# A change to a kernel

A Trainium2 kernel in raw Bass. Each change is traced through the code before it is run; then its result is given, and at the end why.

## The inputs

The reference program's inputs, by name, type and shape:

~~~text
L0_attn_x: float32 [2, 1024, 512]
L0_attn_wq: float32 [512, 4096]
L0_attn_wk: float32 [512, 1024]
L0_attn_wv: float32 [512, 1024]
L0_attn_wo: float32 [4096, 512]
L0_ffn_w12: float32 [1024, 512]
L0_ffn_b12: float32 [1024]
L0_ffn_w3: float32 [512, 512]
L0_ffn_b3: float32 [512]
L0_c: float32 [2, 512]
L0_wmod: float32 [512, 3072]
~~~

## The kernel

This version passes the check below. Parts that the changes do not touch are left out, as marked.

~~~python
from contextlib import ExitStack
import concourse.bass as bass
from concourse import mybir
P = 128
F32 = mybir.dt.float32
F32R = mybir.dt.float32r
U8 = mybir.dt.uint8
ALU = mybir.AluOpType
ACT = mybir.ActivationFunctionType
AX = mybir.AxisListType
EPS = 1e-5
MIN_GATE = 0.25
LOWEST = -3.4028234663852886e38
class Frame:
# ... lines 15 to 19 left out
    def wait(self, sem, per, k):
        if self.regs is None:
            if per * self.s + k > 0:
                self.eng.wait_ge(sem, per * self.s + k)
# ... lines 24 to 28 left out
        self.eng.wait_ge(sem, reg)
# ... lines 30 to 35 left out
def adaln_block(nc, x, wq, wk, wv, wo, w12, b12, w3, b3, cond, wmod, cos, sin, x1_spill, out):
    B, SEQ, D = x.shape
    DH = cos.shape[0]
    NKV = wk.shape[1] // DH
    G = wq.shape[1] // DH // NKV
    M = w3.shape[0]
    KT = D // P
    NT = SEQ // P
# ... lines 44 to 48 left out
    with ExitStack() as ctx:
        def sb(name, shape, dt):
            return ctx.enter_context(nc.sbuf_tensor(name, shape, dt))
        def sem(name):
            return ctx.enter_context(nc.semaphore(name))
# ... lines 54 to 60 left out
        wp = sb("wp", [P, 2, 6, 512], F32R)
# ... lines 62 to 66 left out
        bc = sbr("bc", [P, 3, B, D], F32)
        st = sb("st", [P, 5, 512], F32)
# ... lines 69 to 82 left out
        half = sb("half", [P, 1], F32)
        stat = sb("stat", [P, 2, 6], F32)
        hstat = sb("hstat", [P, 6], F32)
        hmv = sb("hmv", [P, 4], F32)
        mv = sb("mv", [P, 2, 4], F32)
        mx = sb("mx", [P, 2, G], F32)
        nb = sb("nb", [P, 2, G], F32)
        sums = sb("sums", [P, 2, G], F32)
        rs = sb("rs", [P, 2, G], F32)
        wm = [over(f"wm{i}", r, o, [P, KT, 512], F32) for i, (r, o) in enumerate(
            [("qT0", 0), ("qT0", 8192), ("y", 0), ("qT1", 0), ("qT1", 8192), ("y", 8192)])]
        grow = over("grow", "oT", 0, [B, 2, D], F32)
        crow = over("crow", "pT", 0, [B, 2, D], F32)
        gmag = over("gmag", "pm", 0, [B, D], F32)
        sel = over("sel", "xh", 0, [B, B, P], F32)
        c8 = over("c8", "pm", 7168, [B * KT, P], F32)
        hx = over("hx", "bc", 4096, [P, D], F32)
        hm = over("hm", "bc", 6144, [P, D], F32)
        hs = over("hs", "bc", 8192, [P, 2, KT, P], F32R)
        h_dram = [nc.dram_tensor(f"h_dram{i}", (P, 2, KT, SEQ), F32, kind="Internal").ap() for i in range(B)]
        g_dram = nc.dram_tensor("g_dram", (1, 2 * B * D), F32, kind="Internal").ap()
        x1a = over("x1a", "tab", 0, [P, CH, D], F32)
        x1b = over("x1b", "pm", 0, [P, CH, D], F32)
        pS = ctx.enter_context(nc.psum_tensor("pS", [P, 1024], F32))
        pTr, pAv, pOp, pXx, pP0, pP1 = (ctx.enter_context(nc.psum_tensor(n, [P, 512], F32))
                                        for n in ("pTr", "pAv", "pOp", "pXx", "pP0", "pP1"))
        pP = [pP0, pP1]
        s_const, s_tab, s_b3, s_c = sem("s_const"), sem("s_tab"), sem("s_b3"), sem("s_c")
        s_wm = [sem(f"s_wm{i}") for i in range(6)]
        s_cT, s_cact, s_cdve, s_row, s_rowc, s_mod, s_modT, s_gdve, s_gate, s_bc = (sem(n) for n in (
            "s_cT", "s_cact", "s_cdve", "s_row", "s_rowc", "s_mod", "s_modT", "s_gdve", "s_gate", "s_bc"))
        (u_scores, u_fill, u_merge, u_max, u_nbias, u_exp, u_rsum, u_norm, u_trans, u_phi, u_plo, u_mask, u_av,
         u_ohi, u_olo, u_op, u_y) = (sem(n) for n in (
             "u_scores", "u_fill", "u_merge", "u_max", "u_nbias", "u_exp", "u_rsum", "u_norm", "u_trans", "u_phi",
             "u_plo", "u_mask", "u_av", "u_ohi", "u_olo", "u_op", "u_y"))
        j_pe, j_act, j_done = sem("j_pe"), sem("j_act"), sem("j_done")
        v_turn, v_half = sem("v_turn"), sem("v_half")
        r_cos, r_sin, r_sum, r_hi = sem("r_cos"), sem("r_sin"), sem("r_sum"), sem("r_hi")
        w_in = [sem(f"w_in{i}") for i in range(5)]
        w_hi, w_lo = sem("w_hi"), sem("w_lo")
        x_in = [sem(f"x_in{i}") for i in range(2)]
        l_stat, l_var, l_rstd, l_norm, l_hi = (sem(n) for n in ("l_stat", "l_var", "l_rstd", "l_norm", "l_hi"))
        h_in, h_stat, h_var, h_rstd, h_norm, h_tr, h_act, h_hi, h_lo, h_store = (sem(n) for n in (
            "h_in", "h_stat", "h_var", "h_rstd", "h_norm", "h_tr", "h_act", "h_hi", "h_lo", "h_store"))
        h_ld = [sem(f"h_ld{i}") for i in range(2)]
        g_in = sem("g_in")
# ... lines 129 to 136 stand in the diff
        gate_banks = [pAv[:], pOp[:], pXx[:], pAv[:]]
        def window(a, hp):
            return 512 * a + 256 * hp
        def halves(first, step, width):
            return bass.AP(pS, first, [[1024, P], [512 + step, 2], [256, 2], [1, width]])
        def blocks(q, part):
            return q[:, part].rearrange("p h q -> p (h q)").rearrange("p (t h q) -> p t h q", t=2 * CH, h=G)
        block = ctx.enter_context(nc.Block())
        SLOT = {"K": 0, "Q0": 1, "Q1": 2, "Q2": 3, "Q3": 4, "V": 5}
        JOBS_OF_U = [("K", "Q0"), ("Q1",), ("Q2", "Q3"), ("V",)]
        PER_J, PER_U, PER_W, PER_R, PER_V = 12, NT, 10, 10, 2
        JB = 14
        def batch_of(s0):
            return s0 // NKV
        LN0, LN_TILES = 14, 8
        FFN_JOB = JB + PER_J * STEPS - 6
        xseq = [("ln", t) for t in range(NT)] + [("fin", t) for t in range(B * NT)]
        xpos = {e: i for i, e in enumerate(xseq)}
        def x_arrived(eng, e):
            i = xpos[e]
            eng.wait_ge(x_in[i % 2], 16 * (i // 2 + 1))
        def ln_job(L):
            if L < 4:
                return L
            if L < 8:
                return 6 + L
            return FFN_JOB + 12 + L - NT
        def ln_src(L):
            if L < NT:
                return xin[:, xpos[("ln", L)] % 2, :]
            return x1_tile(L)
        def x1_tile(t):
            if t < 4:
                return x1a[:, t, :]
            if t < 8:
                return x1b[:, t - 4, :]
            return y[:, t - 8, :]
        def ln_dst(L, part):
            if L < NT:
                return hT[:, part, :, L * P:(L + 1) * P]
            return qT[(L // 4) % 2][:, part, :, (L % 4) * P:(L % 4 + 1) * P]
        def weight_pieces(u):
            if u == 2:
                return [(6 + h, (wos[:, 0, h], wos[:, 1, h])) for h in range(G)]
            slots = {3: (0, 1, 2), 4: (3, 4), 5: (5,)}[u]
            return [(10 + i, (wp[:, 0, i, :], wp[:, 1, i, :])) for i in slots]
        @block.tensor
        def _(pe):
            def mm3(o, hi_l, lo_l, hi_r, lo_r, start, stop):
                nc.tensor.matmul(o, hi_l, hi_r, start=start, stop=False, skip_group_check=True)
                nc.tensor.matmul(o, hi_l, lo_r, start=False, stop=False, skip_group_check=True)
                return nc.tensor.matmul(o, lo_l, hi_r, start=False, stop=stop, skip_group_check=True)
            def trans(f, u):
# ... lines 190 to 192 left out
                for i in range(G):
                    last = nc.tensor.transpose(
                        pTr[:].rearrange("p (h a q) -> p a h q", h=G, a=2)[:, i // 2, 2 * (i % 2):2 * (i % 2) + 2, :],
                        pr[:, u % 2, i, :], ident[:].rearrange("p (h q) -> p h q", h=2))
                last.then_inc(u_trans, 1)
            def scores(f, u, b):
# ... lines 199 to 202 left out
                for a in range(2):
                    lo = 0 if t else P - 64 * a
                    ks = slice(t * P - P + 64 * a + lo, t * P + 64 * a + 64)
                    for hp in range(2):
# ... lines 207 to 209 left out
                        last = mm3(pS[:, at + lo:at + 192], q_hi, q_lo, kv[:, 0, 0, ks], kv[:, 1, 0, ks], True, True)
                last.then_inc(u_scores, 1)
            def p_times_v(f, u, b):
# ... lines 213 to 215 left out
                for own in ((1, 0) if t else (0,)):
                    tt = t - own
                    v_hi, v_lo = (kv[:, i, 1, tt * P:(tt + 1) * P] for i in range(2))
                    last = mm3(pAv[:], v_hi, v_lo, pm[:, own, 0].rearrange("p h q -> p (h q)"),
                               pm[:, own, 1].rearrange("p h q -> p (h q)"), own == 1 or t == 0, own == 0)
                last.then_inc(u_av, 1)
            def out_proj(f, u):
# ... lines 223 to 225 left out
                for h in range(G):
                    last = mm3(pOp[:], oT[:, 0, h], oT[:, 1, h], wos[:, 0, h], wos[:, 1, h], h == 0, h == G - 1)
                last.then_inc(u_op, 1)
# ... lines 229 to 234 left out
            def project(f, name, ch, j, w, r=None):
# ... lines 236 to 239 left out
                for k in range(KT):
                    last = mm3(o[:], wp[:, 0, i, k * P:(k + 1) * P], wp[:, 1, i, k * P:(k + 1) * P],
                               hT[:, 0, k, ch * CT:(ch + 1) * CT], hT[:, 1, k, ch * CT:(ch + 1) * CT],
                               k == 0, k == KT - 1)
                last.then_inc(j_pe, 1)
            def turn_v(f, j):
                f.wait(j_act, PER_J, j + 1)
                f.wait(j_done, PER_J, j - 5)
                for t in range(CH):
                    last = nc.tensor.transpose(pXx[:, t * P:(t + 1) * P], rB[:, j % 3, t * P:(t + 1) * P], ident[:])
                last.then_inc(v_turn, 1)
            def ln_transpose(L):
# ... lines 252 to 255 left out
                for k in range(KT):
                    last = nc.tensor.transpose(pP[j % 2][:, k * P:(k + 1) * P], xh[:, L % 2, k * P:(k + 1) * P],
                                               ident[:])
                last.then_inc(j_pe, 1)
            def weight_transpose(i):
                j = FFN_JOB + i
                W = 10 * STEPS + i
                bank_free(Frame(pe, 0), 0, j)
                pe.wait_ge(w_in[W % 5], 16 * (W // 5 + 1))
                for k in range(KT):
                    last = nc.tensor.transpose(pP[j % 2][:, k * P:(k + 1) * P], st[:, W % 5, k * P:(k + 1) * P],
                                               ident[:])
                last.then_inc(j_pe, 1)
            def side_transpose(f):
                f.wait(h_norm, 1, 1)
                f.wait(j_done, PER_J, JB + 6)
                for k in range(KT):
                    last = nc.tensor.transpose(pXx[:, k * P:(k + 1) * P], hx[:, k * P:(k + 1) * P], ident[:])
                last.then_inc(h_tr, 1)
# ... lines 275 to 302 left out
            def mod_row(r):
# ... lines 304 to 307 left out
                for k in range(KT):
                    last = nc.tensor.matmul(row_banks[r], csil[:, k, :], wm[w][:, k, :],
                                            start=(k == 0), stop=(k == KT - 1))
                last.then_inc(s_row, 1)
            def mod_columns(kind, copied):
                for i in range(2):
                    pe.wait_ge(s_rowc, copied + i)
                    for k in range(KT):
                        at = 8 * (kind + i) + 2 * k
                        last = nc.tensor.transpose(pXx[:, at:at + B], crow[:, i, k * P:(k + 1) * P], ident[0:B, 0:B])
                last.then_inc(s_mod, 1)
            pe.wait_ge(s_const, 5)
            pe.wait_ge(s_c, 16)
            nc.tensor.transpose(pXx[:, 0:B * KT], c8[:], ident[0:B * KT, 0:B * KT]).then_inc(s_cT, 1)
# ... lines 322 to 375 left out
                        unit_step(f, u, b, lambda: slot_jobs(f, u, b), lambda: slot_late(f, u, b))
                f = Frame(pe, s0 + NKV - 1)
                for u in range(2, NT):
                    def jobs():
                        if b == 0 or u < CH:
                            if u == CH:
                                pe.wait_ge(h_ld[0], 16)
                            slot_jobs(f, u, b)
                        else:
                            for i in (0, 1):
                                weight_pair(u, i)
                    def late():
                        if b == 0 or u < CH:
                            slot_late(f, u, b)
                        else:
                            for i in (2, 3):
                                weight_pair(u, i)
                            if u == 5:
                                side_transpose(f)
                    unit_step(f, u, b, jobs, late)
            def ff_up(i, between=lambda: None):
                c, mp = i // 4, i % 4
                if mp == 0 and c < 2:
                    pe.wait_ge(h_ld[c], 32 + 16 * c)
                elif mp == 0:
                    pe.wait_ge(j_done, ln_job(4 * c + 3) + 1)
                if i >= 2:
                    pe.wait_ge(f_silu, i - 1)
                    pe.wait_ge(f_x4, i - 1)
                banks = [pS[:, 0:512], pS[:, 512:1024]] if i % 2 == 0 else [pTr[:], pAv[:]]
                q = qT[c % 2]
                for part in range(2):
                    m = mp + 4 * part
                    for k in range(KT):
                        last = mm3(banks[part], hT[:, 0, k, m * P:(m + 1) * P], hT[:, 1, k, m * P:(m + 1) * P],
                                   q[:, 0, k, :], q[:, 1, k, :], k == 0, k == KT - 1)
                    if part == 0:
                        between()
                last.then_inc(f_pe, 1)
            def x4_of(c):
                return wos if c % 2 == 0 else kv[:].rearrange("p i a (m t) -> p i (a m) t", m=2)
            def ff_down(i):
                c, t = i // 4, i % 4
                pe.wait_ge(f_lo, 4 * c + 4)
                if i >= 2:
                    pe.wait_ge(f_gated, i - 1)
                elif i == 0:
# ... lines 423 to 432 stand in the diff
            trans(fl, -1)
            pe.wait_ge(u_exp, PER_U * STEPS)
            ff_up(0)
            out_proj(fl, -2)
            p_times_v(fl, -1, 1)
            def last_unit():
                out_proj(fl, -1)
                pe.wait_ge(u_olo, PER_U * STEPS)
            pe.wait_ge(u_plo, PER_U * STEPS)
            ff_up(1, last_unit)
            ff_up(2)
            ff_up(3)
            for i in range(4, 16):
                if i < 12:
                    ln_transpose(4 + i)
                ff_up(i)
                ff_down(i - 4)
            for i in range(12, 16):
                ff_down(i)
        @block.scalar
        def _(act):
            def split_weight(f, dst, W, slot):
                f.wait(w_in[slot], 32, 16 * (W // 5 + 1))
                nc.scalar.copy(dst, st[:, slot, :]).then_inc(w_hi, 1)
            def result_hi(f, u):
                f.wait(u_av, PER_U, u + 1)
                nc.scalar.copy(oT[:, 0].rearrange("p h q -> p (h q)"), pAv[:]).then_inc(u_ohi, 1)
            def p_hi(f, u):
                f.wait(u_trans, PER_U, u + 1)
                f.wait(u_mask, PER_U, u)
                nc.scalar.copy(pT[:, 0].rearrange("p h q -> p (h q)"), pTr[:]).then_inc(u_phi, 1)
            def exps(f, u):
                f.wait(u_nbias, PER_U, u + 1)
                f.wait(u_trans, PER_U, u - 1)
                for i in range(G):
                    at = window(i // 2, i % 2) + 64 * (i // 2)
                    last = nc.scalar.activation(pr[:, u % 2, i, :], pS[:, at:at + P], ACT.Exp,
                                                bias=nb[:, u % 2, i:i + 1], scale=SCALE,
                                                accum_out=sums[:, u % 2, i:i + 1])
                last.then_inc(u_exp, 1)
            def swap(f, j):
                f.wait(j_pe, PER_J, j + 1)
                f.wait(j_done, PER_J, j - 2)
                r = j % 3
                nc.scalar.copy(rB[0:64, r, :], pP[j % 2][64:128, :])
# ... lines 478 to 490 left out
            def v_hi(f, ch, v):
                f.wait(v_turn, PER_V, v)
                nc.scalar.copy(kv[:, 0, 1, ch * CT:(ch + 1) * CT], pXx[:]).then_inc(v_half, 1)
# ... lines 494 to 511 left out
            def ln_act(L):
# ... lines 513 to 517 left out
                for k in range(KT):
                    last = nc.scalar.activation(rA[:, j % 3, k * P:(k + 1) * P], pP[j % 2][:, k * P:(k + 1) * P],
                                                ACT.Identity, bias=modT[:, kind, k, b:b + 1],
                                                scale=modT[:, kind + 1, k, b:b + 1])
                last.then_inc(j_act, 1)
# ... lines 523 to 526 left out
            def weight_tr_act(i):
                j = FFN_JOB + i
                act.wait_ge(j_pe, j + 1)
                dst = hT[:, 0, :, i * P:(i + 1) * P] if i < 8 else wp[:, 0, 0:4, (i - 8) * P:(i - 7) * P]
                last = nc.scalar.copy(dst, pP[j % 2][:].rearrange("p (k t) -> p k t", k=KT))
                last.then_inc(j_act, 1)
            def side_act(f, b):
# ... lines 534 to 536 left out
                for k in range(KT):
                    last = nc.scalar.activation(hm[:, k * P:(k + 1) * P], pXx[:, k * P:(k + 1) * P], ACT.Identity,
                                                bias=modT[:, kind, k, of:of + 1], scale=modT[:, kind + 1, k, of:of + 1])
                last.then_inc(h_act, 1)
# ... lines 541 to 564 left out
            nc.scalar.activation(cT[:, 0].rearrange("p b k -> p (b k)"), pXx[:, 0:B * KT], ACT.Exp, scale=-1.0
# ... lines 566 to 569 left out
            def gate_copies(pair):
                for i in (2 * pair, 2 * pair + 1):
                    act.wait_ge(s_gate, i + 1)
                    nc.scalar.copy(bc[:, i // 2, i % 2, :], gate_banks[i]).then_inc(s_bc, 1)
# ... lines 574 to 576 left out
            split_weight(f0, wp[:, 0, 0, :], 0, 0)
# ... lines 578 to 580 left out
            for k in range(1, 6):
                split_weight(f0, wp[:, 0, k, :], k, k % 5)
# ... lines 583 to 599 left out
            for b in range(B):
# ... lines 601 to 605 left out
                    jobs_act(f, u, b)
                for u in range(2):
                    unit_step(f, u, b, lambda: first_jobs(u), prev=s0 > 0 or u > 0, prev2=s0 > 0)
                if b == 0:
                    act.wait_ge(s_bc, 6)
                    act.dma_start(g_dram, bc[0:1, 1:3].rearrange("a g b d -> a (g b d)")).then_inc(h_store, 16)
                else:
                    act.wait_ge(s_modT, 2)
                with nc.scalar.Fori(s0, s0 + NKV - 1) as s:
                    f = Frame(act, s, regs, s0)
                    for u in range(2, NT + 2):
                        unit_step(f, u, b, lambda: jobs_act(f, u, b, js=u // NT))
                        if u == 6:
                            side_act(f, b)
                f = Frame(act, s0 + NKV - 1)
                for u in range(2, NT):
                    def jobs():
                        if b == 0 or u < CH:
                            jobs_act(f, u, b)
                        elif u < NT - 1:
                            weight_tr_act(4 * (u - CH)), weight_tr_act(4 * (u - CH) + 1)
                    unit_step(f, u, b, jobs, split=b == 0)
                    if u == 6:
                        side_act(f, b)
                    if b == 1 and CH <= u < NT - 1:
                        weight_tr_act(4 * (u - CH) + 2), weight_tr_act(4 * (u - CH) + 3)
            fl = Frame(act, STEPS)
            result_hi(fl, -2)
            p_hi(fl, -1)
            result_hi(fl, -1)
            def ff_act(i):
                c, mp = i // 4, i % 4
                act.wait_ge(f_pe, i + 1)
                if i >= 2:
                    act.wait_ge(f_x4, i - 1)
                bank = pS[:, 0:512] if i % 2 == 0 else pTr[:]
                nc.scalar.activation(pr[:, i % 2].rearrange("p h q -> p (h q)"), bank, ACT.Silu,
                                     bias=b12T[:, mp:mp + 1]).then_inc(f_silu, 1)
                act.wait_ge(f_x4, i + 1)
                if c >= 2 and mp == 0:
                    act.wait_ge(f_out, 4 * (c - 1))
                if c == 0 and mp == 0:
                    act.wait_ge(u_op, PER_U * STEPS)
                x4 = wos if c % 2 == 0 else kv[:].rearrange("p i a (m t) -> p i (a m) t", m=2)
                nc.scalar.copy(x4[:, 0, mp, :], rB[:, i % 3, :]).then_inc(f_hi, 1)
            for i in range(16):
# ... lines 652 to 657 stand in the diff
                f.wait(u_ohi, PER_U, u + 1)
                nc.vector.tensor_tensor(oT[:, 1].rearrange("p h q -> p (h q)"), pAv[:],
                                        oT[:, 0].rearrange("p h q -> p (h q)"), ALU.subtract).then_inc(u_olo, 1)
            def p_lo(f, u):
                f.wait(u_phi, PER_U, u + 1)
                nc.vector.tensor_tensor(pT[:, 1].rearrange("p h q -> p (h q)"), pTr[:],
                                        pT[:, 0].rearrange("p h q -> p (h q)"), ALU.subtract).then_inc(u_plo, 1)
            def merge(f, u):
                f.wait(u_scores, PER_U, u + 1)
                f.stand()
                if u % NT == 0:
                    nc.vector.memset(pS[:, 0:512].rearrange("p (h k) -> p h k", h=2)[:, :, 0:P], LOWEST)
                    nc.vector.memset(pS[:, 512:1024].rearrange("p (h k) -> p h k", h=2)[:, :, 0:64], LOWEST
                                     ).then_inc(u_fill, 1)
                    f.wait(u_fill, 1, u // NT + 1)
                    f.stand()
                nc.vector.copy_predicated(halves(0, P, 64), swapped[:].unsqueeze(2).to_broadcast([P, 2, 2, 64]),
                                          halves(P, -P, 64)).then_inc(u_merge, 1)
                f.wait(u_merge, PER_U, u + 1)
                nc.vector.tensor_reduce(mx[:, u % 2, :].rearrange("p (a h) -> p a h", a=2), halves(0, 64, P),
                                        AX.X, ALU.max, negate=True).then_inc(u_max, 1)
                f.wait(u_max, PER_U, u + 1)
                nc.vector.tensor_scalar(nb[:, u % 2, :], mx[:, u % 2, :], SCALE, None, ALU.mult
                                        ).then_inc(u_nbias, 1)
            def recip(f, u):
                f.wait(u_exp, PER_U, u + 1)
                nc.vector.reciprocal(rs[:, u % 2, :], sums[:, u % 2, :]).then_inc(u_rsum, 1)
            def rope_cos(f, ch, j):
                f.wait(j_act, PER_J, j + 1)
                f.wait(j_done, PER_J, j - 2)
                nc.vector.tensor_tensor(rA[:, j % 3, :], pP[j % 2][:], tab[:, 0, ch * CT:(ch + 1) * CT],
                                        ALU.mult).then_inc(r_cos, 1)
            def rope_sum(f, j, r):
                f.wait(r_sin, PER_R, r)
                f.wait(r_cos, PER_R, r)
                nc.vector.tensor_tensor(rA[:, j % 3, :], rA[:, j % 3, :], rB[:, j % 3, :], ALU.add
                                        ).then_inc(r_sum, 1)
            def rope_lo(f, name, ch, j, r):
                f.wait(r_hi, PER_R, r)
                if name == "K":
                    src = rA[:, j % 3, :]
                    dst, hi = (kv[:, i, 0, ch * CT:(ch + 1) * CT] for i in (1, 0))
                else:
                    src = rA[:, j % 3, :].rearrange("p (t q) -> p t q", q=64)
                    dst, hi = (blocks(qT[ch], i)[:, :, SLOT[name] - 1, :] for i in (1, 0))
                nc.vector.tensor_tensor(dst, src, hi, ALU.subtract).then_inc(j_done, 1)
            def v_lo(f, ch, v):
                f.wait(v_half, PER_V, v)
                nc.vector.tensor_tensor(kv[:, 1, 1, ch * CT:(ch + 1) * CT], pXx[:],
                                        kv[:, 0, 1, ch * CT:(ch + 1) * CT], ALU.subtract).then_inc(j_done, 1)
            def add_y(f, u, b):
# ... lines 709 to 711 left out
                nc.vector.tensor_tensor(y[:, t, :], y[:, t, :], pOp[:], ALU.add).then_inc(u_y, 1)
# ... lines 713 to 736 left out
            def ln_stats(L):
# ... lines 738 to 745 left out
                nc.vector.tensor_scalar(mv[:, L % 2, 2:3], mv[:, L % 2, 1:2], EPS, None, ALU.add
                                        ).then_inc(l_var, 1)
            def ln_apply(L):
# ... lines 749 to 751 left out
                nc.vector.tensor_scalar(xh[:, L % 2, :], ln_src(L), mv[:, L % 2, 0:1], mv[:, L % 2, 3:4],
                                        ALU.subtract, ALU.mult).then_inc(l_norm, 1)
# ... lines 754 to 765 left out
            def weight_tr_lo(i):
                j = FFN_JOB + i
                dve.wait_ge(j_act, j + 1)
                dst, hi = ((hT[:, a, :, i * P:(i + 1) * P] if i < 8 else wp[:, a, 0:4, (i - 8) * P:(i - 7) * P])
# ... lines 770 to 772 left out
            def side_stats(f):
# ... lines 774 to 780 left out
                nc.vector.tensor_scalar(hmv[:, 2:3], hmv[:, 1:2], EPS, None, ALU.add).then_inc(h_var, 1)
            def side_apply(f):
                f.wait(h_rstd, 1, 1)
                nc.vector.tensor_scalar(hx[:], hx[:], hmv[:, 0:1], hmv[:, 3:4], ALU.subtract, ALU.mult
# ... lines 785 to 789 left out
            def split_weight(f, dst, W, slot):
                f.wait(w_hi, PER_W, W + 1)
                nc.vector.tensor_tensor(dst[1], st[:, slot, :], dst[0], ALU.subtract).then_inc(w_lo, 1)
# ... lines 793 to 817 left out
            nc.vector.tensor_scalar(cT[:, 0], cT[:, 0], 1.0, None, ALU.add).then_inc(s_cdve, 1)
# ... lines 819 to 821 left out
            nc.vector.tensor_tensor(csil[:].rearrange("p k b -> p b k"),
                                    pXx[:, 0:B * KT].rearrange("p (b k) -> p b k", b=B), cT[:, 1], ALU.mult
# ... lines 824 to 831 left out
            def mod_out(kind):
                nc.vector.tensor_copy(modT[:, kind], pXx[:, 8 * kind:8 * kind + 8].rearrange(
                    "p (k b) -> p k b", k=KT))
                return nc.vector.tensor_scalar(modT[:, kind + 1], pXx[:, 8 * kind + 8:8 * kind + 16].rearrange(
                    "p (k b) -> p k b", k=KT), 1.0, None, ALU.add)
            dve.wait_ge(s_mod, 1)
            mod_out(0).then_inc(s_modT, 1)
            split_weight(f0, (wp[:, 0, 0, :], wp[:, 1, 0, :]), 0, 0)
            for L in range(4):
                ln_lo(L)
            for k in range(1, 6):
                split_weight(f0, (wp[:, 0, k, :], wp[:, 1, k, :]), k, k % 5)
            def gate_row(gate):
# ... lines 845 to 848 left out
                nc.vector.scalar_tensor_tensor(out=gmag[:], in0=g, scalar=4.0, in1=bank, op0=ALU.mult,
                                               op1=ALU.mult).then_inc(s_gdve, 1)
                dve.wait_ge(s_gdve, 3 * gate + 2)
                nc.vector.scalar_tensor_tensor(out=g, in0=gmag[:], scalar=2 * MIN_GATE, in1=g, op0=ALU.max,
                                               op1=ALU.mult).then_inc(s_gdve, 1)
# ... lines 854 to 870 left out
            for b in range(B):
# ... lines 872 to 880 left out
                if b == 0:
                    dve.wait_ge(s_bc, 4)
                    dve.wait_ge(s_b3, 48)
                    for i in range(B):
                        nc.vector.tensor_tensor(bc[:, 2, i, :], bc[:, 2, i, :], bc[:, 1, i, :], ALU.mult
# ... lines 886 to 898 left out
                            if u < NT - 1:
                                weight_tr_lo(4 * (u - CH)), weight_tr_lo(4 * (u - CH) + 1)
                    def late():
                        if b == 0 or u < CH:
                            late_dve(f, u)
                        elif u < NT - 1:
                            weight_tr_lo(4 * (u - CH) + 2), weight_tr_lo(4 * (u - CH) + 3)
                    unit_step(f, u, b, jobs, late, split=b == 0)
            fl = Frame(dve, STEPS)
            result_lo(fl, -2)
            p_lo(fl, -1)
            add_y(fl, -2, 1)
            result_lo(fl, -1)
            add_y(fl, -1, 1)
            def ff_x4(i):
                mp = i % 4
                dve.wait_ge(f_silu, i + 1)
                if i >= 3:
                    dve.wait_ge(f_hi, i - 2)
                    dve.wait_ge(f_lo, i - 2)
                bank = pS[:, 512:1024] if i % 2 == 0 else pAv[:]
                nc.vector.scalar_tensor_tensor(out=rB[:, i % 3, :], in0=bank, scalar=b12T[:, 4 + mp:5 + mp],
                                               in1=pr[:, i % 2].rearrange("p h q -> p (h q)"), op0=ALU.add,
                                               op1=ALU.mult).then_inc(f_x4, 1)
            def ff_lo(i):
                c, mp = i // 4, i % 4
                dve.wait_ge(f_hi, i + 1)
                x4 = wos if c % 2 == 0 else kv[:].rearrange("p i a (m t) -> p i (a m) t", m=2)
                nc.vector.tensor_tensor(x4[:, 1, mp, :], rB[:, i % 3, :], x4[:, 0, mp, :], ALU.subtract
                                        ).then_inc(f_lo, 1)
            def ff_gate(i):
                dve.wait_ge(f_out, i + 1)
                if i >= 5:
                    dve.wait_ge(s_store[i % 5], 16 * (i // 5))
                if i == 0:
                    dve.wait_ge(g_in, 16)
                nc.vector.tensor_tensor(st[:, i % 5, :], [pOp, pXx][i % 2][:], bc[:, 1, i // 8, :], ALU.mult
                                        ).then_inc(f_gated, 1)
            for i in range(16):
                if 3 <= i < 11:
                    ln_stats(5 + i)
                    ln_apply(5 + i)
                if 4 <= i < 12:
                    ln_lo(4 + i)
                ff_x4(i)
# ... lines 944 to 951 stand in the diff
                f.wait(u_plo, PER_U, u + 1)
                f.wait(u_av, PER_U, u)
                f.stand()
                for own in ((0, 1) if u % NT else (0,)):
                    for part in range(2):
                        sign, op = (1, ALU.is_ge) if own == 0 else (-1, ALU.is_gt)
                        last = nc.gpsimd.affine_select(out=pm[:, own, part], in_=pT[:, part], compare_op=op,
                                                       fill=0.0, base=0, pattern=[[0, G], [sign, P]],
                                                       channel_multiplier=-sign)
                last.then_inc(u_mask, 1)
            def normalise(f, u):
                f.wait(u_rsum, PER_U, u + 1)
                nc.gpsimd.tensor_tensor(pr[:, u % 2], pr[:, u % 2],
                                        rs[:, u % 2, :].unsqueeze(2).to_broadcast([P, G, P]), ALU.mult
                                        ).then_inc(u_norm, 1)
            def rope_sin(f, ch, j):
                f.wait(j_act, PER_J, j + 1)
                nc.gpsimd.tensor_tensor(rB[:, j % 3, :], rB[:, j % 3, :], tab[:, 1, ch * CT:(ch + 1) * CT],
                                        ALU.mult).then_inc(r_sin, 1)
            def jobs_pool(f, u, b, js=0):
                t = u % NT
                jb = JB + (0 if t < CH else 6) + PER_J * js
                for name in JOBS_OF_U[t % CH]:
                    if name != "V":
                        rope_sin(f, 1 if t < CH else 0, jb + SLOT[name])
            def ln_rstd(L):
                pool.wait_ge(l_var, L + 1)
                nc.gpsimd.tensor_tensor(mv[:, L % 2, 3:4], mv[:, L % 2, 2:3], half[:], ALU.pow).then_inc(l_rstd, 1)
            def side_rstd(f):
                f.wait(h_var, 1, 1)
                nc.gpsimd.tensor_tensor(hmv[:, 3:4], hmv[:, 2:3], half[:], ALU.pow).then_inc(h_rstd, 1)
            def unit_step(f, u, b, jobs, prev=True):
                if prev:
                    mask(f, u - 1)
                normalise(f, u)
                jobs()
                if u == 4:
                    side_rstd(f)
            def finish(f, u, b):
                t = u % NT
                f.wait(u_y, PER_U, u + 2)
                pool.wait_ge(s_bc, 2)
                nc.gpsimd.tensor_tensor(y[:, t, :], y[:, t, :], bc[:, 0, b, :], ALU.mult).then_inc(s_gated, 1)
                x_arrived(pool, ("fin", NT * b + t))
                pool.wait_ge(s_gated, NT * b + t + 1)
                nc.gpsimd.tensor_tensor(y[:, t, :], y[:, t, :], xin[:, xpos[("fin", NT * b + t)] % 2, :],
                                        ALU.add).then_inc(s_fin, 1)
# ... lines 999 to 1004 left out
            def residual_bias(i):
# ... lines 1006 to 1010 left out
                nc.gpsimd.tensor_tensor(x1_tile(i), x1_tile(i), bc[:, 2, i // NT, :], ALU.add).then_inc(f_resb, 1)
# ... lines 1012 to 1030 left out
            ln_rstd(6)
            ln_rstd(7)
            pool.wait_ge(s_row, 4)
            pool.memset(y[:, 0:NT // 2], 0.0).then_inc(u_y, 1)
            pool.memset(y[:, NT // 2:NT], 0.0).then_inc(s_zero, NKV - 1)
            regs = loop_registers(pool, "pool", (PER_J, PER_U, 1))
            for b in range(B):
                s0 = b * NKV
                f = Frame(pool, s0)
                for u in range(2):
                    unit_step(f, u, b, lambda: jobs_pool(f, u, b), prev=s0 > 0 or u > 0)
                    if b == 1:
                        finish(f, u - 2, 0)
                        spill(u + 5)
                        clear_y(u + 4)
                if b == 1:
                    spill(7)
                    clear_y(6)
                    clear_y(7)
                with nc.gpsimd.Fori(s0, s0 + NKV - 1) as s:
                    f = Frame(pool, s, regs, s0)
                    for u in range(2, NT + 2):
                        unit_step(f, u, b, lambda: jobs_pool(f, u, b, js=u // NT))
                f = Frame(pool, s0 + NKV - 1)
                for u in range(2, NT):
                    def jobs():
                        if b == 0 or u < CH:
                            jobs_pool(f, u, b)
                    unit_step(f, u, b, jobs)
                    finish(f, u - 2, b)
                    if b == 0 and u >= 3:
                        spill(u - 3)
                    if b == 0 and u >= 4:
                        clear_y(u - 4)
            fl = Frame(pool, STEPS)
            mask(fl, -1)
            finish(fl, -2, 1)
            finish(fl, -1, 1)
            def ff_residual(i):
                pool.wait_ge(f_gated, i + 1)
                pool.wait_ge(f_resb, i + 1)
                nc.gpsimd.tensor_tensor(st[:, i % 5, :], st[:, i % 5, :], x1_tile(i), ALU.add).then_inc(f_res, 1)
            for i in range(16):
                if 3 <= i < 11:
                    ln_rstd(5 + i)
# ... lines 1076 to 1082 stand in the diff
            def load_piece(f, W, src):
                slot = W % 5
                f.wait(w_lo, PER_W, W - 4)
                f.stand()
                sp.dma_start(st[:, slot, :] if src.shape[-1] == 512 and len(src.shape) == 2 else
                             st[:, slot, :].rearrange("p (k n) -> p k n", k=KT), src).then_inc(w_in[slot], 16)
            def column_piece(w, col):
                return w.rearrange("(k p) n -> p k n", p=P)[:, :, bass.ds(col, DH)]
            def load_wo(f, g):
                for h in range(G):
                    load_piece(f, 6 + h, wo[bass.ds(g * (G * DH) + h * DH, DH), :])
            def load_proj(f, g, W):
                load_piece(f, W, column_piece(wk, g * DH))
                for h in range(G):
                    load_piece(f, W + 1 + h, column_piece(wq, g * (G * DH) + h * DH))
                load_piece(f, W + 5, column_piece(wv, g * DH))
            def load_x(i):
                kind, t = xseq[i]
                if i >= 2:
                    before, tb = xseq[i - 2]
                    sp.wait_ge(l_norm if before == "ln" else s_fin, tb + 1)
                sp.dma_start(xin[:, i % 2, :], x[t // NT, (t % NT) * P:(t % NT + 1) * P, :]
                             ).then_inc(x_in[i % 2], 16)
            for i in range(4):
                load_x(i)
            f0 = Frame(sp, 0)
            load_piece(f0, 0, column_piece(wk, 0))
            def load_wmod(i):
                sp.dma_start(wm[i][:], wmod[:, i * D:(i + 1) * D].rearrange("(k p) n -> p k n", p=P)
                             ).then_inc(s_wm[i], 16)
            for h in range(G):
                load_piece(f0, 1 + h, column_piece(wq, h * DH))
                if h == 1:
                    load_wmod(ROW_BLOCK[2])
            sp.dma_start(tab[:, 0, :], cos).then_inc(s_tab, 16)
            sp.dma_start(tab[:, 1, :], sin).then_inc(s_tab, 16)
            load_x(4), load_x(5)
            load_piece(f0, 5, column_piece(wv, 0))
            for i in ROW_BLOCK[3:]:
                load_wmod(i)
            for b in range(B):
                sp.dma_start(bc[:, 2, b, :], b3.rearrange("(a n) -> a n", a=1).broadcast_to([P, D])
                             ).then_inc(s_b3, 16)
            sp.dma_start(b12T[:], b12.rearrange("(m p) -> p m", p=P),
                         allow_slow_non_contiguous=True).then_inc(s_b3, 16)
            for i in range(6, 8):
                load_x(i)
            def load_side(f, b, t):
# ... lines 1131 to 1136 left out
                sp.dma_start(hx[:], src).then_inc(h_in, 16)
            def store_side(f, b, t):
                f.wait(h_lo, 1, 1)
                f.stand()
                sp.dma_start(h_dram[b][:, :, :, bass.ds(t * P, P)], hs[:].bitcast(F32)).then_inc(h_store, 16)
            def load_h(dst, b, ch, tiles):
                at = slice(tiles[0] * P, (tiles[-1] + 1) * P)
                sp.wait_ge(h_store, 16 * (b * NKV + tiles[-1] + 2))
                sp.dma_start(dst.bitcast(F32), h_dram[b][:, :, :, at]).then_inc(h_ld[ch], 16)
            regs = loop_registers(sp, "sp", (PER_W, 16, 1))
            for b in range(B):
                s0 = b * NKV
                with nc.sync.Fori(s0, s0 + NKV - 1) as s:
                    f = Frame(sp, s, regs, s0)
# ... lines 1151 to 1154 left out
                f = Frame(sp, s0 + NKV - 1)
                load_wo(f, NKV - 1)
                load_side(f, b, NKV - 1)
                if b == 1:
                    load_x(16), load_x(17)
                if b == 0:
                    sp.wait_ge(j_pe, JB + PER_J * (NKV - 1))
                    load_h(hT[:, :, :, 0:CT], 0, 0, (0, 1, 2, 3))
                    load_x(8), load_x(9)
                    load_piece(f, 10, column_piece(wk, 0))
                    for h in range(G):
                        load_piece(f, 11 + h, column_piece(wq, h * DH))
                    load_x(10), load_x(11)
                    load_piece(f, 15, column_piece(wv, 0))
                    sp.wait_ge(j_pe, JB + PER_J * (NKV - 1) + 6)
                    load_h(hT[:, :, :, CT:CT + 3 * P], 0, 1, (4, 5, 6))
                    load_x(12), load_x(13)
                    store_side(f, 0, NKV - 1)
                    load_h(hT[:, :, :, CT + 3 * P:SEQ], 0, 1, (7,))
                    load_x(14), load_x(15)
            for i in range(12):
                W = 10 * STEPS + i
                if W - 5 >= 10 * STEPS:
                    sp.wait_ge(j_pe, FFN_JOB + i - 5 + 1)
                else:
                    sp.wait_ge(w_lo, W - 4)
                sp.dma_start(st[:, W % 5, :], w12[i * P:(i + 1) * P, :] if i < 8 else
                             w3[(i - 8) * P:(i - 7) * P, :]).then_inc(w_in[W % 5], 16)
                for tile in {3: (10, 11), 7: (12,), 11: (13,)}.get(i, ()):
                    load_x(xpos[("fin", tile)])
                if i == 8:
                    sp.wait_ge(j_done, JB + PER_J * (STEPS - 1) + 5)
                    for t in range(4):
                        sp.wait_ge(s_spill[t], 16)
                    sp.dma_start(x1a[:], x1_spill[0:CT, :].rearrange("(t p) d -> p t d", p=P)
                                 ).then_inc(x1_in[0], 16)
            sp.wait_ge(u_scores, PER_U * STEPS - CH)
            load_h(qT[0][:], 1, 0, (0, 1, 2, 3))
            store_side(Frame(sp, STEPS - 1), 1, NKV - 1)
            sp.wait_ge(u_scores, PER_U * STEPS)
            load_h(qT[1][:], 1, 1, (4, 5, 6, 7))
            sp.dma_start(bc[:, 1:3].rearrange("p g b d -> p (g b d)"), g_dram.broadcast_to([P, 2 * B * D])
                         ).then_inc(g_in, 16)
            for tile in (14, 15):
                load_x(xpos[("fin", tile)])
            for t in range(4, 8):
# ... lines 1201 to 1212 stand in the diff
    import numpy as _np
    import concourse.bacc as _bacc
    from concourse import mybir as _mybir
    from concourse.bass_utils import run_bass_kernel_spmd as _run
    nc = _bacc.Bacc("TRN2", target_bir_lowering=False, num_devices=1)
    arrays, args = {}, []
    def take(name, a):
        arrays[name] = a
        args.append(nc.dram_tensor(name, a.shape, _mybir.dt.from_np(a.dtype), kind="ExternalInput").ap())
    for name in _INS:
        take(f"in_{name}_dram", _np.ascontiguousarray(inputs[name]))
    seq, dh = inputs["L0_attn_x"].shape[1], 128
    half = dh // 2
    freq = (10000.0 ** (-_np.arange(half) / half)).astype(_np.float32)
    angle = (freq[:, None] * _np.arange(seq, dtype=_np.float32)[None, :]).astype(_np.float64)
    take("rope_cos", _np.concatenate([_np.cos(angle), _np.cos(angle)]).astype(_np.float32))
    take("rope_sin", _np.concatenate([-_np.sin(angle), _np.sin(angle)]).astype(_np.float32))
    spill = nc.dram_tensor("x1_spill", (seq, 512), _mybir.dt.float32, kind="Internal").ap()
    out = nc.dram_tensor("out_0_dram", (2, 1024, 512), _mybir.dt.float32, kind="ExternalOutput").ap()
    adaln_block(nc, *args, spill, out)
    r = _run(nc, [arrays], core_ids=[0])
    return r.results[0]["out_0_dram"]
~~~

## The check

Each version is built for the chip and then run in the instruction-level simulator with its race detector on. The run must end, and the outputs must be finite and agree with the reference within bounds. A version can fail by a data race, a semaphore race, a deadlock, NaN or inf, wrong values, a read of memory that it has not written, or a refusal by the build. The simulator fills memory that was never written with NaN and refuses most reads of bytes that still belong to an earlier tile. The race detector takes semaphore waits and drains, with what follows from them, as order. Queue order serves between TensorE's matmuls and transposes, except in the row-tile case below; on another engine it does not order a compute instruction's write after an earlier compute instruction's read, whatever the distance. It also counts as data races, when nothing orders them, two engines on one PSUM bank and 32-partition quadrant, reads included; two matmuls from different row tiles of one tiling mode into one bank and quadrant; and two Pool instructions in which different Q7 cores both read or both write the same 16 partitions, the cores being counted from each operand's start partition. A wait on an engine's compute instruction covers its earlier compute instructions. Most reads of SBUF or PSUM bytes last written under another tensor's name are refused, padding included.

## Change 1, to the kernel above

~~~diff
--- before.py
+++ after.py
@@ -129,8 +129,8 @@
         s_gated, s_fin, s_zero = sem("s_gated"), sem("s_fin"), sem("s_zero")
         s_spill = [sem(f"s_spill{i}") for i in range(NT)]
         x1_in = [sem(f"x1_in{i}") for i in range(2)]
-        f_pe, f_silu, f_x4, f_hi, f_lo, f_out, f_gated, f_res, f_resb = (sem(n) for n in (
-            "f_pe", "f_silu", "f_x4", "f_hi", "f_lo", "f_out", "f_gated", "f_res", "f_resb"))
+        f_pe, f_silu, f_x4, f_hi, f_lo, f_out, f_gated, f_res, f_resb, f_last = (sem(n) for n in (
+            "f_pe", "f_silu", "f_x4", "f_hi", "f_lo", "f_out", "f_gated", "f_res", "f_resb", "f_last"))
         s_store = [sem(f"s_store{i}") for i in range(5)]
         ROW_BLOCK = [0, 1, 2, 5, 3, 4]
         row_banks = [bank[0:B, :] for bank in (pTr, pAv, pOp, pAv, pTr, pOp)]
@@ -423,10 +423,11 @@
                     pe.wait_ge(u_y, PER_U * STEPS + 1)
                 o = [pOp, pXx][i % 2]
                 x4 = x4_of(c)
-                for m in range(4):
-                    last = mm3(o[:], x4[:, 0, m, t * P:(t + 1) * P], x4[:, 1, m, t * P:(t + 1) * P],
-                               wp[:, 0, m, :], wp[:, 1, m, :], m == 0, m == 3)
-                last.then_inc(f_out, 1)
+                for n in ((slice(0, 256), slice(256, 512)) if i == 15 else (slice(0, 512),)):
+                    for m in range(4):
+                        last = mm3(o[:, n], x4[:, 0, m, t * P:(t + 1) * P], x4[:, 1, m, t * P:(t + 1) * P],
+                                   wp[:, 0, m, n], wp[:, 1, m, n], m == 0, m == 3)
+                    last.then_inc(f_out, 1)
             fl = Frame(pe, STEPS)
             pe.wait_ge(j_done, FFN_JOB + 12)
             p_times_v(fl, -2, 1)
@@ -652,6 +653,8 @@
                 if 4 <= i < 12:
                     ln_act(4 + i)
                 ff_act(i)
+            act.wait_ge(f_last, 2)
+            act.dma_start(out[1, 7 * P:8 * P, 256:512], st[:, 0, 256:512]).then_inc(s_store[0], 16)
         @block.vector
         def _(dve):
             def result_lo(f, u):
@@ -944,8 +947,16 @@
                 ff_lo(i)
                 if i >= 4:
                     ff_gate(i - 4)
-            for i in range(12, 16):
+            for i in range(12, 15):
                 ff_gate(i)
+            dve.wait_ge(s_store[0], 48)
+            for h in range(2):
+                n = slice(256 * h, 256 * h + 256)
+                dve.wait_ge(f_out, 16 + h)
+                nc.vector.tensor_tensor(st[:, 0, n], pXx[:, n], bc[:, 1, 1, n], ALU.mult).then_inc(f_gated, 1)
+                dve.wait_ge(f_gated, 16 + h)
+                dve.wait_ge(f_resb, 16)
+                nc.vector.tensor_tensor(st[:, 0, n], st[:, 0, n], x1_tile(15)[:, n], ALU.add).then_inc(f_last, 1)
         @block.gpsimd
         def _(pool):
             def mask(f, u):
@@ -1076,7 +1087,7 @@
                 residual_bias(i)
                 if i >= 4:
                     ff_residual(i - 4)
-            for i in range(12, 16):
+            for i in range(12, 15):
                 ff_residual(i)
         @block.sync
         def _(sp):
@@ -1201,12 +1212,14 @@
                 sp.wait_ge(s_spill[t], 16)
             sp.wait_ge(u_av, PER_U * STEPS)
             sp.dma_start(x1b[:], x1_spill[CT:2 * CT, :].rearrange("(t p) d -> p t d", p=P)).then_inc(x1_in[1], 16)
-            for i in range(2 * NT):
+            for i in range(2 * NT - 1):
                 sp.wait_ge(f_res, i + 1)
                 sp.dma_start(out[i // NT, (i % NT) * P:(i % NT + 1) * P, :], st[:, i % 5, :]
                              ).then_inc(s_store[i % 5], 16)
+            sp.wait_ge(f_last, 1)
+            sp.dma_start(out[1, 7 * P:8 * P, 0:256], st[:, 0, 0:256]).then_inc(s_store[0], 16)
             for i in range(5):
-                sp.wait_ge(s_store[i], 16 * ((2 * NT - i + 4) // 5))
+                sp.wait_ge(s_store[i], 16 * (5 if i == 0 else 3))
 _INS = ["L0_attn_x", "L0_attn_wq", "L0_attn_wk", "L0_attn_wv", "L0_attn_wo", "L0_ffn_w12", "L0_ffn_b12", "L0_ffn_w3",
         "L0_ffn_b3", "L0_c", "L0_wmod"]
 def kernel(**inputs):
~~~

### Trace

1. Hunks in order.
   - Semaphores: adds `f_last`.
   - PE `ff_down`: for `i == 15` the output splits into columns 0:256 and 256:512 of `o`, with one `f_out` increment per half. Other `i` keep `slice(0, 512)`.
   - ACT: after its loop it waits `f_last >= 2`, then issues a DMA of `st[:, 0, 256:512]` to `out`, adding 16 to `s_store[0]`.
   - DVE: `ff_gate` stops at 14. Tile 15 is gated and added to the residual by halves in `st[:, 0]`, with `f_gated` and `f_last` increments.
   - Pool: `ff_residual(15)` is dropped.
   - SP: the store loop ends at 14. The first half of tile 15 is stored after `f_last >= 1`, and the final waits have new constants.

2. `f_out` counts. `ff_down(0)` to `ff_down(14)` give 15 increments. Tile 15 gives 16 after columns 0:256 and 17 after columns 256:512. DVE waits `f_out, 16 + h`, so 16 for h=0 and 17 for h=1. `ff_gate(14)` waits 15. PE is the only incrementer and its matmuls complete in program order, so each value has a single meaning.

3. Which bank does tile 15 use? `o = [pOp, pXx][i % 2]` with i=15 gives `pXx`. That tensor is `[P, 512]` F32, 512 × 4 = 2048 bytes per partition, so exactly one PSUM bank on all four quadrants. Both halves therefore lie in one bank: bytes 0–1023 and 1024–2047.

4. Does the second half's start flag harm the first? At n=256:512, `m == 0` starts a new group. The Trainium skill's PSUM page says the first-matmul flag clears the written bits of the whole 2 KiB bank, and leaves the data alone. The first half's last matmul (m=3, third product) is already issued ahead of it and nothing accumulates there again. The values in columns 0:256 stay right.

5. Is the first half's read ordered against the second half's writes? In time, PE issues 12 matmuls into `pXx[:, 0:256]`, and the last carries `then_inc(f_out, 1)`, making 16. PE then goes straight on to `for n` second trip: 12 matmuls into `pXx[:, 256:512]`, with no wait between the trips. DVE, once `dve.wait_ge(f_out, 16)` passes, runs `tensor_tensor(st[:, 0, n], pXx[:, n], bc[:, 1, 1, n], ALU.mult)` on columns 0:256. For h=0 nothing makes DVE wait for 17, and nothing makes PE wait for `f_gated` 16 before the second trip. So a VectorE read and TensorE writes meet in one bank, in every quadrant, unordered. The bytes are disjoint, but that does not help: the same page states that two different engines on one bank and 32-partition quadrant collide even at disjoint columns, and that the hardware raises an error for it. The check counts this pair as a data race.

6. Could a wait elsewhere order the pair by accident? Before its first read DVE also waits `s_store[0], 48`, which comes from the stores of tiles 0, 5 and 10. That store wait depends on tile 10's residual and is not tied to the PE's tile 15. PE's `if i >= 2: pe.wait_ge(f_gated, i - 1)` for i=15 asks for 14, the gate of tile 13, and that is before either trip. Neither puts the half-0 read before or after the half-1 matmuls. The suspicion stands.

7. `f_gated` counts. Gates 0..14 give 15, and halves give 16 and 17. DVE waits `f_gated, 16 + h` before reading `st[:, 0, n]` back, so the same-engine read after write is semaphore-guarded. Pool's `ff_residual(14)` needs 15, which arrives.

8. `st` slot 0. Tile 15 % 5 = 0; the earlier output tiles in it are 0, 5, 10, whose stores bring `s_store[0]` to 16, 32, 48. DVE waits 48 before writing, and later increments of that semaphore need `f_last`, which comes from DVE afterwards. The wait for 48 cannot be met by the wrong increments.

9. Residual operand. `x1_tile(15)` is `y[:, 7, :]`; DVE waits `f_resb, 16`, reached after Pool's sixteenth `residual_bias`. Pool's loop runs `residual_bias(i)` for i up to 15 and no longer touches `x1_tile(15)` after it. `bc[:, 1, 1, n]` is the slice that `i // 8 = 1` gave before, with `g_in` already awaited by DVE at i=0. At most one operand of each tensor op is in PSUM.

10. Stores. SP sends columns 0:256 after `f_last >= 1`; ACT sends 256:512 after 2. They read disjoint bytes and write disjoint columns of `out`. The DVE half-1 writes are also disjoint from SP's source. Both DMAs share `s_store[0]`, but only the full total is awaited: 3×16 + 2×16 = 80 = 16 × 5. Slots 1 to 4 hold tiles {1,6,11}, {2,7,12}, {3,8,13}, {4,9,14}, three each, giving 48. SP's loop reaches `f_res` 15, which Pool's residuals 0..14 supply.

11. Deadlock? The chain PE → DVE → SP/ACT goes forward only, and ACT's final wait sits after its last `ff_act`, so it blocks nothing needed upstream. All counts are reachable.

12. Operands. `wp[:, 0, m, n]` has 256 columns and matches `o[:, n]`. `st` is F32 and `out` slices are `[128, 256]`, so both DMA sides agree without a cast.

13. Weighing. Counts, slots, values and endings hold. The single fault is the overlap in `pXx`: the half-0 VectorE read against the half-1 matmuls, with no wait either way. It is present on every run as an unordered pair, and nothing earlier in the kernel fails. The forecast is a data race by PSUM bank conflict at tile 15.

Verdict before the run: it fails with a data race (chance of passing: 3 in 100).

### Result

The version failed with a data race.

~~~text
PsumBankConflict: PSUM bank conflict (core 0): DVE READ(pXx) and the earlier PE WRITE(pXx) both use PSUM bank 5, partitions 0-31, and nothing orders them: the earlier instruction is PE instruction #7545 and engine DVE is only synchronized with PE instructions through #7533.
Prior Instruction I-3425 :  PE Matmult out=[dt.float32@pXx_set+256:[[512, 128], [1, 256]]] in=[dt.float32r@wp_set+1792:[[6144, 128], [1, 256]], dt.float32r@kv_set+3968:[[4096, 128], [1, 128]]] start_tensor_calc=False stop_tensor_calc=True tile_size=(128, 128) tile_position=(0, 0)  update:S[f_out]++1
Current Instruction I-6280 : DVE TensorTensor wait:S[f_out]>=16 out=[dt.float32@st_set:[[2560, 128], [1, 256]]] in=[dt.float32@pXx_set:[[512, 128], [1, 256]], dt.float32@bc_set+1536:[[3072, 128], [1, 256]]] op=AluOpType.mult  update:S[f_gated]++1
~~~

## Trying a fix

Step 5 found this fault. PE #7545 is the second half's last product, into `pXx_set+256`; #7533, twelve products earlier, ends the first half and raises `f_out` to 16. The `DVE READ(pXx)` waits only for that count, so bank 5 is shared unordered.

~~~diff
--- before.py
+++ after.py
@@ -426,5 +426,6 @@
                 for n in ((slice(0, 256), slice(256, 512)) if i == 15 else (slice(0, 512),)):
                     for m in range(4):
-                        last = mm3(o[:, n], x4[:, 0, m, t * P:(t + 1) * P], x4[:, 1, m, t * P:(t + 1) * P],
+                        last = mm3((pAv if n.start else o)[:, n], x4[:, 0, m, t * P:(t + 1) * P],
+                                   x4[:, 1, m, t * P:(t + 1) * P],
                                    wp[:, 0, m, n], wp[:, 1, m, n], m == 0, m == 3)
                     last.then_inc(f_out, 1)
@@ -954,5 +955,5 @@
                 n = slice(256 * h, 256 * h + 256)
                 dve.wait_ge(f_out, 16 + h)
-                nc.vector.tensor_tensor(st[:, 0, n], pXx[:, n], bc[:, 1, 1, n], ALU.mult).then_inc(f_gated, 1)
+                nc.vector.tensor_tensor(st[:, 0, n], [pXx, pAv][h][:, n], bc[:, 1, 1, n], ALU.mult).then_inc(f_gated, 1)
                 dve.wait_ge(f_gated, 16 + h)
                 dve.wait_ge(f_resb, 16)
~~~

The second half moves to `pAv`, a separate bank, so the first gate can overlap its matmuls. The new risk is an earlier user of `pAv`: its last reader is `ff_x4(15)`, which DVE runs before `ff_lo(15)`, and `ff_down(12)` already waits for `f_lo` 16. Counts and the two stores stay as they were. A second fault behind the first is possible, but none shows in the printed lines. Chance of passing: 93 in 100.

The patched version passed the check.

The run confirms that the separate bank removes the conflict and that no second fault was behind it in the check; the patched version was not run on a chip. The patch cures the fault: the first half's gate may still run beside the second half's matmuls, and no wait is added. It gives up only that `pAv` is taken for tile 15. Waiting for `f_out` 17 before both gates would also order the pair, but would lose that overlap.

## Why change 1 failed

The deciding rule stands in the Trainium skill's PSUM page and in the check: two engines on one bank and 32-partition quadrant must be ordered, even at disjoint columns. Before the change the single `f_out` increment followed all of the tile's matmuls, so the wait covered every write. A chip can be harmed too, where the two accesses meet in time: the page reports a collision error, status 1004, with wrong data in colliding reads. The chip was not run.

The trace in hindsight. The forecast was right, and steps 5 and 6 decided it; both hold. Step 5 found the pair unordered, and step 6 closed the other possible orderings: for i=15 PE waits for `f_gated` 14, before either trip. The patched version keeps the halved gating, the two stores and the final waits of 80 and 48, so its pass bears out steps 2, 7, 8, 10 and 11 for the check.

To carry over. When a PSUM tile is split so that one part is read while TensorE fills the next, check that the parts lie in different banks (or quadrants), or that a wait orders the read against the later matmuls; disjoint columns in one bank do not suffice.
